# A change to a kernel

A Trainium2 kernel in Tile for eight cores. Each change is traced through the code before it is run; then its result is given, and at the end why.

## The inputs

From the reference program:

~~~python
kernel_name = 'mk_xattn_seq_d2_seqx_r4_f9a3ee'
~~~

The reference program's inputs, by name, type and shape, before any split over the cores:

~~~text
x: bfloat16 [128, 128, 256]
ctx_1024: bfloat16 [128, 128, 256]
mask_1x1xSxS2_fk1: bfloat16 [1, 1, 128, 128]
mask_Bx1x1xS2_fk0: bfloat16 [128, 1, 1, 128]
L0_xattn_mask: bfloat16 [256, 256]
L0_xattn_wq: bfloat16 [128, 16, 3]
L0_xattn_wk: bfloat16 [128, 16, 3]
L0_xattn_wv: bfloat16 [128, 16, 3]
L0_xattn_gamma: bfloat16 [128]
L0_xattn_beta: bfloat16 [128]
L1_xattn_mha1_wq: bfloat16 [256, 256]
L1_xattn_mha1_bq: bfloat16 [256]
L1_xattn_mha1_wk: bfloat16 [256, 256]
L1_xattn_mha1_bk: bfloat16 [256]
L1_xattn_mha1_wv: bfloat16 [256, 256]
L1_xattn_mha1_bv: bfloat16 [256]
L1_xattn_mha1_wo: bfloat16 [256, 256]
L1_xattn_mha1_bo: bfloat16 [256]
L1_xattn_mha2_wq: bfloat16 [256, 256]
L1_xattn_mha2_bq: bfloat16 [256]
L1_xattn_mha2_wk: bfloat16 [256, 256]
L1_xattn_mha2_bk: bfloat16 [256]
L1_xattn_mha2_wv: bfloat16 [256, 256]
L1_xattn_mha2_bv: bfloat16 [256]
L1_xattn_mha2_wo: bfloat16 [256, 256]
L1_xattn_mha2_bo: bfloat16 [256]
L1_xattn_ffn_w1: bfloat16 [256, 1024]
L1_xattn_ffn_b1: bfloat16 [1024]
L1_xattn_ffn_w2: bfloat16 [1024, 256]
L1_xattn_ffn_b2: bfloat16 [256]
L1_xattn_ln1_g: bfloat16 [256]
L1_xattn_ln1_b: bfloat16 [256]
L1_xattn_ln2_g: bfloat16 [256]
L1_xattn_ln2_b: bfloat16 [256]
L1_xattn_ln3_g: bfloat16 [256]
L1_xattn_ln3_b: bfloat16 [256]
~~~

## The kernel

This version passes the check below.

~~~python
from concourse import bass, mybir
from concourse.masks import make_identity
F32 = mybir.dt.float32
BF = mybir.dt.bfloat16
ACT = mybir.ActivationFunctionType
ALU = mybir.AluOpType
AX = mybir.AxisListType
NU = 8
LAG = 5
SHIFT2 = 30.0
SUM_LO, SUM_HI = 1e-30, 1e30
def input_shard_spec():
    ax = ("core_a", "core_b", "hbm")
    return {
        "x": (ax, None, None),
        "ctx_1024": (ax, None, None),
        "mask_Bx1x1xS2_fk0": (ax, None, None, None),
    }
class NS:
    pass
def bc(ap, n):
    return ap.unsqueeze(1).to_broadcast([128, n, ap.shape[1]])
def load_unit(tc, P, u, ins):
    nc = tc.nc
    ts = []
    for n, src in (("xp", "x"), ("cp", "ctx_1024")):
        t = P.io.tile([128, 2, 258], BF, name=n)
        nc.sync.dma_start(out=t[:, :, 1:257], in_=ins[src][bass.ds(2 * u, 2), :, :].rearrange("b c l -> c b l"))
        nc.gpsimd.tensor_copy(t[:, :, 0:258:257], t[:, :, 2:256:253])
        ts.append(t)
    return ts
def setup_a(tc, ins, P):
    nc = tc.nc
    W = NS()
    W.safe = False
    c = P.const
    m8 = c.tile([128, 8], F32, name="m8")
    nc.gpsimd.memset(m8[:], 1.0)
    nc.gpsimd.affine_select(out=m8[:], in_=m8[:], pattern=[[-16, 8]], compare_op=ALU.is_ge, fill=0.0, base=0, channel_multiplier=1)
    nc.gpsimd.affine_select(out=m8[:], in_=m8[:], pattern=[[16, 8]], compare_op=ALU.is_ge, fill=0.0, base=15, channel_multiplier=-1)
    W.ident = c.tile([128, 128], BF, name="ident")
    make_identity(nc, W.ident[:])
    wc = {}
    for n in ("wq", "wk", "wv"):
        wc[n] = c.tile([128, 16, 3], BF, name="w_c" + n)
        nc.scalar.dma_start(out=wc[n][:], in_=ins["L0_xattn_" + n][:, :, :])
    W.io0 = load_unit(tc, P, 0, ins)
    m0 = c.tile([128, 2, 256], BF, name="w_m0")
    nc.sync.dma_start(out=m0[:], in_=ins["L0_xattn_mask"][:, :].rearrange("(t p) k -> p t k", p=128))
    meo = c.tile([128, 2], F32, name="meo")
    W.me, W.mo = meo[:, 0:1], meo[:, 1:2]
    for n in ("wq", "wk", "wv"):
        wt = c.tile([128, 3, 128], BF, name="ct" + n)
        ps = P.ps.tile([128, 3, 128], BF, name="ps_w", tag="a")
        for t in range(3):
            ex = P.tmp.tile([128, 8, 16], BF, name="ex")
            nc.vector.tensor_tensor(out=ex[:], in0=bc(wc[n][:, :, t], 8), in1=m8[:].unsqueeze(2).to_broadcast([128, 8, 16]), op=ALU.mult)
            nc.tensor.transpose(ps[:, t, :], ex[:].rearrange("p g i -> p (g i)"), W.ident[:])
        nc.vector.tensor_copy(wt[:], ps[:])
        setattr(W, "c" + n, wt)
        if n == "wq":
            nc.vector.tensor_reduce(out=meo[:], in_=m8[:].rearrange("p (g e) -> p e g", e=2), axis=AX.X, op=ALU.add)
    e0 = c.tile([128, 2, 256], BF, name="e0")
    nc.scalar.activation(e0[:], m0[:], ACT.Exp, scale=-1e9)
    W.e0 = e0
    ps = P.ps.tile([128, 2, 128], BF, name="ps_m", tag="a")
    for t in range(2):
        nc.tensor.transpose(ps[:, t, :], e0[:, t, t * 128:(t + 1) * 128], W.ident[:])
    W.e0d = c.tile([128, 2, 128], BF, name="e0d")
    nc.vector.tensor_copy(W.e0d[:], ps[:])
    W.eps = {}
    for e in (1e-5, 1e-6):
        W.eps[e] = c.tile([128, 1], F32, name="eps%d" % len(W.eps))
        nc.vector.memset(W.eps[e][:], e)
    W.onec = c.tile([128, 1], BF, name="onec")
    nc.vector.memset(W.onec[:], 1.0)
    W.va0 = [c.tile([128, 4, 8, 17], BF, name="va0_%d" % i) for i in range(3)]
    W.va1 = [c.tile([128, 2, 16, 17], BF, name="va1_%d" % i) for i in range(3)]
    W.va2 = [c.tile([128, 2, 16, 17], BF, name="va2_%d" % i) for i in range(3)]
    for v in W.va0 + W.va1 + W.va2:
        nc.vector.memset(v[:, :, :, 16:17], 1.0)
    return W
def setup_b(tc, ins, P, W):
    nc = tc.nc
    c = P.const
    def load(name, shape, ap, eng):
        t = c.tile(shape, BF, name="w_" + name)
        eng.dma_start(out=t[:], in_=ap)
        return t
    W.g0 = load("g0", [128, 128], ins["L0_xattn_gamma"][:].unsqueeze(0).to_broadcast([128, 128]), nc.sync)
    W.b0 = load("b0", [128, 128], ins["L0_xattn_beta"][:].unsqueeze(0).to_broadcast([128, 128]), nc.sync)
    for n in ("wk", "wq", "wv", "wo"):
        setattr(W, "mha1" + n, load("mha1" + n, [128, 2, 256], ins["L1_xattn_mha1_" + n][:, :].rearrange("(t p) f -> p t f", p=128), nc.sync))
    rows = c.tile([28, 128], BF, name="vrows")
    names = ["mha1_bq", "mha1_bk", "mha1_bv", "mha2_bq", "mha2_bk", "mha2_bv", "ln1_g", "ln1_b", "ln2_g", "ln2_b"]
    r = 0
    W.col = {}
    for i, n in enumerate(names):
        nc.sync.dma_start(out=rows[r:r + 2, :], in_=ins["L1_xattn_" + n][:].rearrange("(t p) -> t p", p=128))
        W.col[n] = r
        r += 2
    nc.sync.dma_start(out=rows[r:r + 8, :], in_=ins["L1_xattn_ffn_b1"][:].rearrange("(t p) -> t p", p=128))
    W.col["ffn_b1"] = r
    mb = load("mb", [128, 128], ins["mask_1x1xSxS2_fk1"][0, 0, 0:1, :].to_broadcast([128, 128]), nc.sync)
    brow = c.tile([1, 3, 256], BF, name="brow")
    for i, n in enumerate(("mha1_bo", "mha2_bo", "ffn_b2")):
        nc.sync.dma_start(out=brow[:, i, :], in_=ins["L1_xattn_" + n][:].unsqueeze(0))
    m2 = load("m2", [16, 128], ins["mask_Bx1x1xS2_fk0"][:, 0, 0, :], nc.sync)
    for n in ("wk", "wq", "wv", "wo"):
        setattr(W, "mha2" + n, load("mha2" + n, [128, 2, 256], ins["L1_xattn_mha2_" + n][:, :].rearrange("(t p) f -> p t f", p=128), nc.sync))
    W.w1 = load("w1", [128, 2, 1024], ins["L1_xattn_ffn_w1"][:, :].rearrange("(t p) f -> p t f", p=128), nc.sync)
    W.w2 = load("w2", [128, 8, 256], ins["L1_xattn_ffn_w2"][:, :].rearrange("(t p) f -> p t f", p=128), nc.sync)
    W.g3 = load("g3", [128, 256], ins["L1_xattn_ln3_g"][:].unsqueeze(0).to_broadcast([128, 256]), nc.sync)
    W.b3 = load("b3", [128, 256], ins["L1_xattn_ln3_b"][:].unsqueeze(0).to_broadcast([128, 256]), nc.sync)
    ps = P.ps.tile([128, 28], BF, name="ps_v", tag="a")
    nc.tensor.transpose(ps[:], rows[:], W.ident[0:28, 0:28])
    W.cols = c.tile([128, 28], F32, name="cols")
    nc.vector.tensor_copy(W.cols[:], ps[:])
    colsb = c.tile([128, 28], BF, name="colsb")
    nc.vector.tensor_copy(colsb[:], W.cols[:])
    W.ones2 = c.tile([128, 128], BF, name="ones2")
    nc.vector.memset(W.ones2[:], 0.0)
    nc.vector.memset(W.ones2[0:1, :], 1.0)
    W.brows = c.tile([128, 3, 256], BF, name="brows")
    nc.vector.memset(W.brows[:], 0.0)
    for i, k in enumerate(("mha1", "mha2")):
        ps = P.ps.tile([1, 256], F32, name="ps_b", tag="a")
        cv = W.col[k + "_bv"]
        for t in range(2):
            nc.tensor.matmul(ps[:], colsb[:, cv + t:cv + t + 1], getattr(W, k + "wo")[:, t, :], start=(t == 0), stop=(t == 1))
        nc.vector.tensor_tensor(out=W.brows[0:1, i, :], in0=ps[:], in1=brow[:, i, :], op=ALU.add)
    nc.vector.tensor_copy(W.brows[0:1, 2, :], brow[:, 2, :])
    W.rg, W.rb = {}, {}
    for i, n in ((1, "ln1"), (2, "ln2")):
        W.rg[n] = load("rg" + n, [128, 256], ins["L1_xattn_%s_g" % n][:].unsqueeze(0).to_broadcast([128, 256]), nc.sync)
        t = load("rb" + n, [128, 256], ins["L1_xattn_%s_b" % n][:].unsqueeze(0).to_broadcast([128, 256]), nc.sync)
        ps = P.ps.tile([128, 256], F32, name="ps_r", tag="a")
        nc.tensor.matmul(ps[:], W.ones2[:], W.brows[:, i, :], start=True, stop=True)
        W.rb[n] = c.tile([128, 256], BF, name="rbb" + n)
        nc.vector.tensor_tensor(out=W.rb[n][:], in0=ps[:], in1=t[:], op=ALU.add)
    ps = P.ps.tile([128, 16], BF, name="ps_m2", tag="a")
    nc.tensor.transpose(ps[:], m2[:], W.ident[0:16, 0:16])
    W.m2c = c.tile([128, 16], F32, name="m2c")
    nc.vector.tensor_scalar(W.m2c[:], ps[:], -1e9, -SHIFT2, op0=ALU.mult, op1=ALU.add)
    W.mb = mb
    pieces = (-3992977408.0, -7012352.0, -10240.0)
    assert sum(pieces) == -4e9
    pid3 = c.tile([128, 4], F32, name="pid3")
    nc.gpsimd.iota(pid3[:], pattern=[[-32, 4]], base=0, channel_multiplier=1, allow_small_or_imprecise_dtypes=True)
    sel = c.tile([128, 3, 4], F32, name="sel")
    for i in range(3):
        nc.vector.tensor_scalar(sel[:, i, :], pid3[:], float(i), pieces[i], op0=ALU.is_equal, op1=ALU.mult)
    val = c.tile([128, 1], F32, name="val")
    nc.vector.tensor_reduce(out=val[:], in_=sel[:], axis=AX.XY, op=ALU.add)
    W.crow = c.tile([128, 512], BF, name="crow")
    nc.vector.memset(W.crow[:], 1.0)
    nc.vector.tensor_scalar(W.crow[:], W.crow[:], val[:], None, op0=ALU.mult)
    mm = c.tile([128, 1], F32, name="mm")
    nc.vector.tensor_reduce(out=mm[:], in_=mb[:], axis=AX.X, op=ALU.min)
    W.mmb = c.tile([128, 1], F32, name="mmb")
    nc.vector.tensor_scalar(W.mmb[:], mm[:], 1e9, None, op0=ALU.mult)
def rstd_of(nc, P, W, mv, n, eps):
    ln = P.st.tile([128, 4], F32, name="ln")
    nc.scalar.activation(ln[:, 0:n], mv[:, 0:n, 1], ACT.Ln, bias=W.eps[eps][:])
    rs = P.st.tile([128, 4], F32, name="rs")
    nc.scalar.activation(rs[:, 0:n], ln[:, 0:n], ACT.Exp, scale=-0.5)
    return rs
def masked_pair(nc, P, W, qf, shape, tag):
    qe = P.w.tile(shape, BF, name="qe" + tag)
    qo = P.w.tile(shape, BF, name="qo" + tag)
    nc.vector.tensor_scalar(qe[:], qf[:], W.me, None, op0=ALU.mult)
    nc.gpsimd.tensor_scalar(qo[:], qf[:], W.mo, 1.0, op0=ALU.mult, op1=ALU.mult)
    return qe, qo
def rc_of(P, W, u, o):
    if W.safe:
        return P.st.tile([128, 16], F32, name="src")[:]
    return P.rc[:, 96 * u + o:96 * u + o + 16]
def layer0(tc, P, W, u, ins):
    nc = tc.nc
    xp, cp = W.io0 if u is P.u0 else load_unit(tc, P, u, ins)
    psq = P.ps.tile([128, 2, 256], F32, name="psq", tag="a")
    for t in range(3):
        nc.tensor.matmul(psq[:], W.cwq[:, t, :], xp[:, :, t:t + 256], start=(t == 0), stop=(t == 2))
    qf = P.w.tile([128, 2, 256], BF, name="qf0")
    nc.scalar.copy(qf[:], psq[:])
    qe, qo = masked_pair(nc, P, W, qf, [128, 2, 256], "0")
    yield
    psk = P.ps.tile([128, 2, 256], F32, name="psk", tag="a")
    for t in range(3):
        nc.tensor.matmul(psk[:], W.cwk[:, t, :], cp[:, :, t:t + 256], start=(t == 0), stop=(t == 2))
    kf = P.w.tile([128, 2, 256], BF, name="kf0")
    nc.vector.tensor_copy(kf[:], psk[:])
    yield
    psv = P.ps.tile([128, 4, 128], F32, name="psv", tag="a")
    for b in range(2):
        for kt in range(2):
            for t in range(3):
                nc.tensor.matmul(psv[:, b * 2 + kt, :], cp[:, b, kt * 128 + t:kt * 128 + t + 128], W.cwv[:, t, :], start=(t == 0), stop=(t == 2))
    va = W.va0[0 if W.safe else u % 3]
    nc.scalar.copy(va[:, :, :, 0:16], psv[:].rearrange("p k (h d) -> p k h d", d=16))
    yield
    pt0, pt1 = {}, {}
    sc = float(8.0 ** -0.5)
    def scores0(b):
        ss = [P.ps2.tile([128, 2, 512], F32, name="s2", tag="s") for _ in range(2)]
        for e, q in ((0, qe), (1, qo)):
            for g in range(4):
                r = 32 * g
                nc.tensor.matmul(ss[g // 2][:, g % 2, e * 256:(e + 1) * 256], kf[r:r + 32, b, 0:128], q[r:r + 32, b, :], start=True, stop=True)
        for half in range(2):
            p = P.pt.tile([128, 4, 256], BF, name="pt0")
            nc.scalar.activation(p[:].rearrange("p (g e) q -> p g (e q)", g=2), ss[half][:], ACT.Exp, scale=sc)
            nc.gpsimd.tensor_tensor(out=p[:, :, 0:128], in0=p[:, :, 0:128], in1=bc(W.e0d[:, 0, :], 4), op=ALU.mult)
            pt0[b, half] = p
    def scores1():
        ss = [P.ps2.tile([128, 2, 512], F32, name="s2", tag="s") for _ in range(2)]
        for b in range(2):
            for e, q in ((0, qe), (1, qo)):
                for g in range(4):
                    r = 32 * g
                    o = (b * 2 + e) * 128
                    nc.tensor.matmul(ss[g // 2][:, g % 2, o:o + 128], kf[r:r + 32, b, 128:256], q[r:r + 32, b, 128:256], start=True, stop=True)
        for half in range(2):
            p = P.pt.tile([128, 8, 128], BF, name="pt1")
            nc.scalar.activation(p[:].rearrange("p (g e) q -> p g (e q)", g=2), ss[half][:], ACT.Exp, scale=sc)
            (nc.vector if u < 3 else nc.gpsimd).tensor_tensor(out=p[:], in0=p[:], in1=bc(W.e0d[:, 1, :], 8), op=ALU.mult)
            pt1[half] = p
    if not W.safe:
        scores1()
        yield
        yield
        scores0(0)
        yield
        yield
        scores0(1)
        yield
        yield
    psc = P.ps.tile([128, 4, 128], BF, name="psc", tag="a")
    for b in range(2):
        for t in range(2):
            nc.tensor.transpose(psc[:, b * 2 + t, :], cp[:, b, 1 + t * 128:129 + t * 128], W.ident[:])
    cT = P.l.tile([128, 4, 128], BF, name="cT")
    nc.vector.tensor_copy(cT[:], psc[:])
    yield
    xr = P.w.tile([128, 4, 128], F32, name="xr")
    mv = P.st.tile([128, 4, 2], F32, name="mv")
    bs = P.st.tile([128, 4, 6], F32, name="bs")
    for b in range(2):
        po = P.ps.tile([128, 16, 17], F32, name="po", tag="a")
        for qt in range(2):
            for h in range(8):
                if W.safe:
                    r, q = 32 * (h // 2), (qe, qo)[h % 2]
                    pT = safe_head(nc, P, W, q[r:r + 32, b, qt * 128:(qt + 1) * 128], kf[r:r + 32, b, :], W.M0[:, qt, :], sc)
                    for kt in range(2):
                        nc.tensor.matmul(po[:, qt * 8 + h, :], pT[:, kt, :], va[:, b * 2 + kt, h, :], start=(kt == 0), stop=(kt == 1))
                    continue
                half, ge = h // 4, h % 4
                nc.tensor.matmul(po[:, qt * 8 + h, :], pt0[b, half][:, ge, qt * 128:(qt + 1) * 128], va[:, b * 2, h, :], start=True, stop=(qt == 0))
                if qt == 1:
                    nc.tensor.matmul(po[:, qt * 8 + h, :], pt1[half][:, (ge // 2) * 4 + b * 2 + ge % 2, :], va[:, b * 2 + 1, h, :], start=False, stop=True)
        psx = P.ps.tile([128, 2, 128], BF, name="psx", tag="a")
        for qt in range(2):
            nc.tensor.transpose(psx[:, qt, :], xp[:, b, 1 + qt * 128:129 + qt * 128], W.ident[:])
        rc = rc_of(P, W, u, 16 * b)
        nc.vector.reciprocal(rc, po[:, :, 16])
        on = P.w.tile([128, 16, 16], F32, name="on0")
        nc.vector.tensor_tensor(out=on[:], in0=po[:, :, 0:16], in1=rc.unsqueeze(2).to_broadcast([128, 16, 16]), op=ALU.mult)
        nc.vector.tensor_tensor(out=xr[:, 2 * b:2 * b + 2, :], in0=psx[:], in1=on[:].rearrange("p (t h) d -> p t (h d)", t=2), op=ALU.add)
        yield
        for qt in range(2):
            nc.vector.bn_stats(out=bs[:, 2 * b + qt, :], in_=xr[:, 2 * b + qt, :])
        for qt in range(2):
            nc.vector.bn_aggr(out=mv[:, 2 * b + qt, :], in_=bs[:, 2 * b + qt, :])
    yield
    rs = rstd_of(nc, P, W, mv, 4, 1e-5)
    yield
    z = P.w.tile([128, 4, 128], BF, name="z0")
    for i in range(4):
        nc.vector.tensor_scalar(z[:, i, :], xr[:, i, :], mv[:, i, 0:1], rs[:, i:i + 1], op0=ALU.subtract, op1=ALU.mult)
    x1 = P.l.tile([128, 4, 128], BF, name="x1")
    nc.vector.tensor_tensor(out=x1[:], in0=z[:], in1=bc(W.g0[:], 4), op=ALU.mult)
    nc.vector.tensor_tensor(out=x1[:], in0=x1[:], in1=bc(W.b0[:], 4), op=ALU.add)
    return x1, cT
def mha(tc, P, W, u, k, xq, xkv, res=None):
    nc = tc.nc
    first = k == "mha1"
    wq, wk, wv, wo = (getattr(W, k + n) for n in ("wq", "wk", "wv", "wo"))
    xq4 = xq[:].rearrange("p (b t) c -> p b t c", b=2)
    xk4 = xkv[:].rearrange("p (b t) c -> p b t c", b=2)
    def proj(w, x4, bias, name):
        ps = P.ps.tile([128, 2, 2, 128], F32, name="psp", tag="a")
        for t in range(2):
            for dt in range(2):
                nc.tensor.matmul(ps[:, t, :, :], w[:, dt, t * 128:(t + 1) * 128], x4[:, :, dt, :], start=(dt == 0), stop=(dt == 1))
        o = P.w.tile([128, 2, 2, 128], BF, name=name)
        cb = W.col[k + bias]
        nc.vector.tensor_tensor(out=o[:].rearrange("p t b c -> p t (b c)"), in0=ps[:].rearrange("p t b c -> p t (b c)"),
                                in1=W.cols[:, cb:cb + 2].unsqueeze(2).to_broadcast([128, 2, 256]), op=ALU.add)
        return o
    qf = proj(wq, xq4, "_bq", "qf" + k)
    yield
    kf = proj(wk, xk4, "_bk", "kf" + k)
    qe, qo = masked_pair(nc, P, W, qf, [128, 2, 2, 128], k)
    yield
    psv = P.ps.tile([128, 2, 256], F32, name="psv1", tag="a")
    for b in range(2):
        for dt in range(2):
            nc.tensor.matmul(psv[:, b, :], xk4[:, b, dt, :], wv[:, dt, :], start=(dt == 0), stop=(dt == 1))
    if first:
        va = W.va1[0 if W.safe else u % 3]
        nc.scalar.copy(va[:, :, :, 0:16], psv[:].rearrange("p b (h d) -> p b h d", d=16))
    else:
        va = W.va2[0 if W.safe else u % 3]
        nc.scalar.copy(va[:, :, :, 0:16], psv[:].rearrange("p b (h d) -> p b h d", d=16))
    yield
    ats = []
    for b in range(2):
        pts = []
        if not W.safe:
            ss = [P.ps2.tile([128, 2, 512], F32, name="s2", tag="s") for _ in range(2)]
            if first:
                for g in range(4):
                    r = 32 * g
                    nc.tensor.matmul(ss[g // 2][:, g % 2, :], W.mb[r:r + 3, :], W.crow[r:r + 3, :], start=True, stop=False)
            for t in range(2):
                for e, q in ((0, qe), (1, qo)):
                    for g in range(4):
                        r = 32 * g
                        o = (t * 2 + e) * 128
                        nc.tensor.matmul(ss[g // 2][:, g % 2, o:o + 128], kf[r:r + 32, t, b, :], q[r:r + 32, t, b, :], start=not first, stop=(not first or (t == 1 and e == 1)))
            bias = W.mmb[:] if first else W.m2c[:, 2 * u + b:2 * u + b + 1]
            for half in range(2):
                p = P.pt.tile([128, 2, 4, 128], BF, name="ptm")
                nc.scalar.activation(p[:].rearrange("p g e q -> p g (e q)"), ss[half][:], ACT.Exp, scale=0.25, bias=bias)
                pts.append(p)
            yield
            yield
        po = P.ps.tile([128, 16, 17], F32, name="po1", tag="a")
        for h in range(16):
            t, g, e = h // 8, (h % 8) // 2, h % 2
            if W.safe:
                r, q = 32 * g, (qe, qo)[e]
                pT = safe_head(nc, P, W, q[r:r + 32, t, b, :], kf[r:r + 32, t, b, :], (W.M1 if first else W.M2[b])[:], 0.25)
                nc.tensor.matmul(po[:, h, :], pT[:, 0, :], va[:, b, h, :], start=True, stop=True)
                continue
            nc.tensor.matmul(po[:, h, :], pts[g // 2][:, g % 2, t * 2 + e, :], va[:, b, h, :], start=True, stop=True)
        rc = rc_of(P, W, u, (32 if first else 64) + 16 * b)
        nc.vector.reciprocal(rc, po[:, :, 16])
        at = P.w.tile([128, 16, 16], BF, name="at" + k)
        nc.vector.tensor_tensor(out=at[:], in0=po[:, :, 0:16], in1=rc.unsqueeze(2).to_broadcast([128, 16, 16]), op=ALU.mult)
        ats.append(at)
    yield
    psT = P.ps.tile([128, 4, 128], BF, name="psT", tag="a")
    for b in range(2):
        for t in range(2):
            nc.tensor.transpose(psT[:, b * 2 + t, :], ats[b][:, 8 * t:8 * t + 8, :].rearrange("p h d -> p (h d)"), W.ident[:])
    aT = P.w.tile([128, 4, 128], BF, name="aT" + k)
    nc.vector.tensor_copy(aT[:], psT[:])
    yield
    psy = P.ps.tile([128, 2, 256], F32, name="psy", tag="a")
    for b in range(2):
        if first:
            nc.tensor.matmul(psy[:, b, :], W.ones2[:], W.brows[:, 0, :], start=True, stop=False)
            for t in range(2):
                nc.tensor.matmul(psy[:, b, t * 128:(t + 1) * 128], xq[:, b * 2 + t, :], W.ident[:], start=False, stop=False)
        for t in range(2):
            nc.tensor.matmul(psy[:, b, :], aT[:, b * 2 + t, :], wo[:, t, :], start=(not first and t == 0), stop=(t == 1))
    z = yield from norm(tc, P, W, psy, "1" if first else "2", res)
    yield
    name = "ln1" if first else "ln2"
    psz = P.ps.tile([128, 2, 2, 128], BF, name="psz", tag="a")
    for b in range(2):
        for t in range(2):
            nc.tensor.transpose(psz[:, b, t, :], z[:, b, t * 128:(t + 1) * 128], W.ident[:])
    o = P.l.tile([128, 4, 128], BF, name="o" + name)
    o4 = o[:].rearrange("p (b t) c -> p b t c", b=2)
    cg, cb = W.col[name + "_g"], W.col[name + "_b"]
    for t in range(2):
        nc.vector.tensor_scalar(o4[:, :, t, :], psz[:, :, t, :], W.cols[:, cg + t:cg + t + 1], W.cols[:, cb + t:cb + t + 1], op0=ALU.mult, op1=ALU.add)
    rn = P.l.tile([128, 2, 256], BF, name="r" + name, bufs=3)
    nc.gpsimd.tensor_tensor(out=rn[:], in0=z[:], in1=bc(W.rg[name][:], 2), op=ALU.mult)
    nc.gpsimd.tensor_tensor(out=rn[:], in0=rn[:], in1=bc(W.rb[name][:], 2), op=ALU.add)
    return o, rn
def norm(tc, P, W, psy, tag, r):
    nc = tc.nc
    ys = P.w.tile([128, 2, 256], F32, name="ys")
    if r is None:
        nc.scalar.copy(ys[:], psy[:])
    else:
        nc.vector.tensor_tensor(out=ys[:], in0=psy[:], in1=r[:], op=ALU.add)
    yield
    bs = P.st.tile([128, 4, 6], F32, name="bs")
    mv = P.st.tile([128, 4, 2], F32, name="mv")
    for b in range(2):
        nc.vector.bn_stats(out=bs[:, b, :], in_=ys[:, b, :])
    for b in range(2):
        nc.vector.bn_aggr(out=mv[:, b, :], in_=bs[:, b, :])
    yield
    rs = rstd_of(nc, P, W, mv, 2, 1e-6)
    yield
    z = P.w.tile([128, 2, 256], BF, name="z" + tag)
    for b in range(2):
        nc.vector.tensor_scalar(z[:, b, :], ys[:, b, :], mv[:, b, 0:1], rs[:, b:b + 1], op0=ALU.subtract, op1=ALU.mult)
    return z
def ffn(tc, P, W, u, x2, r):
    nc = tc.nc
    x4 = x2[:].rearrange("p (b t) c -> p b t c", b=2)
    hT = P.w.tile([128, 8, 2, 128], BF, name="hT")
    cb = W.col["ffn_b1"]
    for mp in range(4):
        ps = P.ps.tile([128, 2, 2, 128], F32, name="psh", tag="a")
        for i in range(2):
            m = 2 * mp + i
            for dt in range(2):
                nc.tensor.matmul(ps[:, i, :, :], W.w1[:, dt, m * 128:(m + 1) * 128], x4[:, :, dt, :], start=(dt == 0), stop=(dt == 1))
        for i in range(2):
            m = 2 * mp + i
            if W.safe or u >= 4 or mp % 2 == 0:
                nc.scalar.activation(hT[:, m, :, :], ps[:, i, :, :], ACT.Relu, bias=W.cols[:, cb + m:cb + m + 1])
            else:
                nc.vector.tensor_scalar(hT[:, m, :, :], ps[:, i, :, :], W.cols[:, cb + m:cb + m + 1], 0.0, op0=ALU.add, op1=ALU.max)
        yield
    psy = P.ps.tile([128, 2, 256], F32, name="psy", tag="a")
    for b in range(2):
        for m in range(8):
            nc.tensor.matmul(psy[:, b, :], hT[:, m, b, :], W.w2[:, m, :], start=(m == 0), stop=(m == 7))
    z = yield from norm(tc, P, W, psy, "3", r)
    yield
    ot = P.w.tile([128, 514], BF, name="ofin")
    o = ot[:, 0:512].rearrange("p (b l) -> p b l", b=2)
    eng = nc.vector if W.safe or u == NU - 1 else nc.gpsimd
    eng.tensor_tensor(out=o, in0=z[:], in1=bc(W.g3[:], 2), op=ALU.mult)
    eng.tensor_tensor(out=o, in0=o, in1=bc(W.b3[:], 2), op=ALU.add)
    return ot
def send(tc, P, u, o, out):
    nc = tc.nc
    n = o.shape[1]
    every = P.ev.tile([128, 8, n], BF, name="every%d" % n, tag="e")
    with tc.collective(replica_groups=[list(range(8))], shared_outs=[every[:]], sems=1, stream=u) as cc:
        (recv,) = cc.sems
        inc = cc.remote_dma_broadcast_einops(every[:], o, remote_sem=recv, repeat="R p f -> S p R f")
        cc.wait_inc(recv, inc, acquire=[every[:]])
    dst = out[:, :, :].rearrange("(r n) c l -> n c r l", r=8)
    for b in range(2):
        nc.sync.dma_start(out=dst[2 * u + b], in_=every[:, :, b * 256:(b + 1) * 256])
    return every
def good_parts(tc, P, W, ins, dst):
    nc = tc.nc
    n = 96 * NU
    ok = P.const.tile([128, 8], F32, name="okc")
    j0 = P.tmp.tile([128, 128], BF, name="j0")
    nc.vector.tensor_scalar(j0[:], W.e0[:, 0, 128:256], 0.0, 0.0, op0=ALU.is_equal, op1=ALU.add, accum_out=ok[:, 0:1])
    nc.vector.tensor_scalar(j0[:], W.e0[:, 1, 0:128], 1.0, 0.0, op0=ALU.is_equal, op1=ALU.add, accum_out=ok[:, 1:2])
    mf = P.const.tile([128, 128], BF, name="w_mf")
    nc.sync.dma_start(out=mf[:], in_=ins["mask_1x1xSxS2_fk1"][0, 0, :, :])
    nc.vector.scalar_tensor_tensor(j0[:], mf[:], 1.0, W.mb[:], op0=ALU.mult, op1=ALU.is_equal, accum_out=ok[:, 2:3])
    junk = P.tmp.tile([128, n], F32, name="junkr")
    nc.vector.tensor_scalar(junk[:], P.rc[:], 1.0 / SUM_HI, 0.0, op0=ALU.is_ge, op1=ALU.add, accum_out=ok[:, 3:4])
    nc.vector.tensor_scalar(junk[:], P.rc[:], 1.0 / SUM_LO, 0.0, op0=ALU.is_le, op1=ALU.add, accum_out=ok[:, 4:5])
    tot = P.st.tile([128, 1], F32, name="tot")
    nc.vector.tensor_reduce(out=tot[:], in_=ok[:, 0:5], axis=AX.X, op=ALU.add)
    nc.vector.tensor_scalar(dst, tot[:].to_broadcast([128, 2]), float(2 * n + 3 * 128), None, op0=ALU.is_equal)
def good_count(tc, P, W, parts):
    nc = tc.nc
    ps = P.ps.tile([1, 8], F32, name="ps_g", tag="a")
    nc.tensor.matmul(ps[:], W.onec[:], parts, start=True, stop=True)
    sm = P.st.tile([1, 1], F32, name="sm")
    nc.vector.tensor_reduce(out=sm[:], in_=ps[:], axis=AX.X, op=ALU.add)
    cnt = P.const.tile([1, 1], mybir.dt.int32, name="cnt")
    nc.vector.tensor_copy(cnt[:], sm[:])
    return cnt
def safe_head(nc, P, W, q, k, mask, scale):
    n = k.shape[1]
    s = P.ps.tile([128, n], F32, name="ss", tag="s")
    nc.tensor.matmul(s[:], q, k, start=True, stop=True)
    lg = P.w.tile([128, n], F32, name="lg")
    nc.vector.scalar_tensor_tensor(lg[:], s[:], scale, mask, op0=ALU.mult, op1=ALU.add)
    mx = P.st.tile([128, 1], F32, name="mx")
    nc.vector.tensor_reduce(out=mx[:], in_=lg[:], axis=AX.X, op=ALU.max)
    nc.vector.tensor_scalar(lg[:], lg[:], mx[:], None, op0=ALU.subtract)
    p = P.w.tile([128, n], BF, name="sp")
    nc.scalar.activation(p[:], lg[:], ACT.Exp)
    pT = P.ps.tile([128, n // 128, 128], BF, name="spT", tag="t")
    for t in range(n // 128):
        nc.tensor.transpose(pT[:, t, :], p[:, t * 128:(t + 1) * 128], W.ident[:])
    o = P.w.tile([128, n // 128, 128], BF, name="pTs")
    nc.vector.tensor_copy(o[:], pT[:])
    return o
def safe_pass(tc, P, W, ins, out):
    nc = tc.nc
    W.safe = True
    W.M0 = P.const.tile([128, 2, 256], F32, name="M0")
    W.M1 = P.const.tile([128, 128], F32, name="M1")
    t0 = P.w.tile([128, 2, 256], BF, name="t0")
    nc.sync.dma_start(out=t0[:], in_=ins["L0_xattn_mask"][:, :].rearrange("(t p) k -> p t k", p=128))
    nc.vector.tensor_scalar(W.M0[:], t0[:], -1e9, None, op0=ALU.mult)
    t1 = P.w.tile([128, 128], BF, name="t1")
    nc.sync.dma_start(out=t1[:], in_=ins["mask_1x1xSxS2_fk1"][0, 0, :, :])
    nc.vector.tensor_scalar(W.M1[:], t1[:], -1e9, None, op0=ALU.mult)
    res = P.const.tile([128, 2 * NU, 256], BF, name="res")
    with tc.For_i(0, NU, 1) as i:
        W.M2 = []
        for b in range(2):
            t2 = P.w.tile([128, 128], BF, name="t2")
            nc.sync.dma_start(out=t2[:], in_=ins["mask_Bx1x1xS2_fk0"][bass.ds(2 * i + b, 1), 0, 0, :].to_broadcast([128, 128]))
            m = P.w.tile([128, 128], F32, name="M2")
            nc.vector.tensor_scalar(m[:], t2[:], -1e9, None, op0=ALU.mult)
            W.M2.append(m)
        g = body(tc, P, W, i, ins)
        try:
            while True:
                next(g)
        except StopIteration as e:
            nc.vector.tensor_copy(res[:, bass.ds(2 * i, 2), :], e.value[:, 0:512].rearrange("p (b l) -> p b l", b=2))
    for u in range(NU):
        send(tc, P, u, res[:, 2 * u:2 * u + 2, :].rearrange("p b l -> p (b l)"), out)
def unit(tc, P, W, u, ins, out):
    o = yield from body(tc, P, W, u, ins)
    yield
    last = u == NU - 1
    if last:
        good_parts(tc, P, W, ins, o[:, 512:514])
    every = send(tc, P, u, o[:] if last else o[:, 0:512], out)
    if last:
        P.cnt = good_count(tc, P, W, every[:, :, 512])
def body(tc, P, W, u, ins):
    x1, cT = yield from layer0(tc, P, W, u, ins)
    yield
    o1, r1 = yield from mha(tc, P, W, u, "mha1", x1, x1)
    yield
    o2, r2 = yield from mha(tc, P, W, u, "mha2", o1, cT, r1)
    yield
    return (yield from ffn(tc, P, W, u, o2, r2))
def run(gens, lag, at_step):
    live, step = [], 0
    gens = list(gens)
    while gens or live:
        if step in at_step:
            at_step[step]()
        if gens and step % lag == 0:
            live.append(gens.pop(0))
        for g in list(live):
            try:
                next(g)
            except StopIteration:
                live.remove(g)
        step += 1
def kernel(tc, ins, outs):
    nc = tc.nc
    P = NS()
    with tc.sbuf_pool(name="const", bufs=1) as P.const:
        with (
            tc.sbuf_pool(name="tmp", bufs=2) as P.tmp,
            tc.sbuf_pool(name="io", bufs=4) as P.io,
            tc.sbuf_pool(name="w", bufs=2) as P.w,
            tc.sbuf_pool(name="l", bufs=4) as P.l,
            tc.sbuf_pool(name="st", bufs=12) as P.st,
            tc.sbuf_pool(name="pt", bufs=6) as P.pt,
            tc.sbuf_pool(name="ev", bufs=3) as P.ev,
            tc.psum_pool(name="ps", bufs=4) as P.ps,
            tc.psum_pool(name="ps2", bufs=2) as P.ps2,
        ):
            P.rc = P.const.tile([128, 96 * NU], F32, name="rcs")
            nc.scalar.preload_act_table_set("natural_log_exp_and_others")
            P.u0 = 0
            W = setup_a(tc, ins, P)
            gens = [unit(tc, P, W, u, ins, outs[0]) for u in range(NU)]
            with tc.manual_schedule(engines={mybir.EngineType.PE}):
                run(gens, LAG, {4: lambda: setup_b(tc, ins, P, W)})
        good = nc.values_load(P.cnt[:], min_val=0, max_val=1024)
        with tc.If(good < 1024):
            with (
                tc.sbuf_pool(name="s_const", bufs=1) as P.const,
                tc.sbuf_pool(name="s_io", bufs=1) as P.io,
                tc.sbuf_pool(name="s_w", bufs=1) as P.w,
                tc.sbuf_pool(name="s_l", bufs=2) as P.l,
                tc.sbuf_pool(name="s_st", bufs=4) as P.st,
                tc.sbuf_pool(name="s_ev", bufs=2) as P.ev,
                tc.psum_pool(name="s_ps", bufs=2) as P.ps,
            ):
                P.u0 = None
                safe_pass(tc, P, W, ins, outs[0])
~~~

## The check

Each version is built for the chip and then run in the instruction-level simulator with its race detector on. The run must end, and the outputs must be finite and agree with the reference within bounds. A version can fail by a data race, a semaphore race, a deadlock, NaN or inf, wrong values, a read of memory that it has not written, or a refusal by the build. The simulator fills memory that was never written with NaN and refuses most reads of bytes that still belong to an earlier tile. Tile gives a tile its slot at its first write; tiles of one tag take their slots in the order in which the code first writes them, while other ready work may be reordered; a deadlock over slots is found when the kernel is built.

## Change 1, to the kernel above

~~~diff
--- before.py
+++ after.py
@@ -6,7 +6,9 @@
 ALU = mybir.AluOpType
 AX = mybir.AxisListType
 NU = 8
-LAG = 5
+LIVE = 6
+STAGGER = 4
+GAP = 2000
 SHIFT2 = 30.0
 SUM_LO, SUM_HI = 1e-30, 1e30
 def input_shard_spec():
@@ -44,7 +46,7 @@
     for n in ("wq", "wk", "wv"):
         wc[n] = c.tile([128, 16, 3], BF, name="w_c" + n)
         nc.scalar.dma_start(out=wc[n][:], in_=ins["L0_xattn_" + n][:, :, :])
-    W.io0 = load_unit(tc, P, 0, ins)
+    P.io_next = load_unit(tc, P, 0, ins)
     m0 = c.tile([128, 2, 256], BF, name="w_m0")
     nc.sync.dma_start(out=m0[:], in_=ins["L0_xattn_mask"][:, :].rearrange("(t p) k -> p t k", p=128))
     meo = c.tile([128, 2], F32, name="meo")
@@ -112,6 +114,15 @@
     W.w2 = load("w2", [128, 8, 256], ins["L1_xattn_ffn_w2"][:, :].rearrange("(t p) f -> p t f", p=128), nc.sync)
     W.g3 = load("g3", [128, 256], ins["L1_xattn_ln3_g"][:].unsqueeze(0).to_broadcast([128, 256]), nc.sync)
     W.b3 = load("b3", [128, 256], ins["L1_xattn_ln3_b"][:].unsqueeze(0).to_broadcast([128, 256]), nc.sync)
+    W.rg, W.rbl = {}, {}
+    for n in ("ln1", "ln2"):
+        W.rg[n] = load("rg" + n, [128, 256], ins["L1_xattn_%s_g" % n][:].unsqueeze(0).to_broadcast([128, 256]), nc.sync)
+        W.rbl[n] = load("rb" + n, [128, 256], ins["L1_xattn_%s_b" % n][:].unsqueeze(0).to_broadcast([128, 256]), nc.sync)
+    W.late = rows, brow, m2, mb
+def setup_c(tc, P, W, ins):
+    nc = tc.nc
+    c = P.const
+    rows, brow, m2, mb = W.late
     ps = P.ps.tile([128, 28], BF, name="ps_v", tag="a")
     nc.tensor.transpose(ps[:], rows[:], W.ident[0:28, 0:28])
     W.cols = c.tile([128, 28], F32, name="cols")
@@ -130,10 +141,9 @@
             nc.tensor.matmul(ps[:], colsb[:, cv + t:cv + t + 1], getattr(W, k + "wo")[:, t, :], start=(t == 0), stop=(t == 1))
         nc.vector.tensor_tensor(out=W.brows[0:1, i, :], in0=ps[:], in1=brow[:, i, :], op=ALU.add)
     nc.vector.tensor_copy(W.brows[0:1, 2, :], brow[:, 2, :])
-    W.rg, W.rb = {}, {}
+    W.rb = {}
     for i, n in ((1, "ln1"), (2, "ln2")):
-        W.rg[n] = load("rg" + n, [128, 256], ins["L1_xattn_%s_g" % n][:].unsqueeze(0).to_broadcast([128, 256]), nc.sync)
-        t = load("rb" + n, [128, 256], ins["L1_xattn_%s_b" % n][:].unsqueeze(0).to_broadcast([128, 256]), nc.sync)
+        t = W.rbl[n]
         ps = P.ps.tile([128, 256], F32, name="ps_r", tag="a")
         nc.tensor.matmul(ps[:], W.ones2[:], W.brows[:, i, :], start=True, stop=True)
         W.rb[n] = c.tile([128, 256], BF, name="rbb" + n)
@@ -177,20 +187,27 @@
     return P.rc[:, 96 * u + o:96 * u + o + 16]
 def layer0(tc, P, W, u, ins):
     nc = tc.nc
-    xp, cp = W.io0 if u is P.u0 else load_unit(tc, P, u, ins)
+    if W.safe:
+        xp, cp = load_unit(tc, P, u, ins)
+    else:
+        xp, cp = P.io_next
+        if u + 1 < NU:
+            P.io_next = load_unit(tc, P, u + 1, ins)
+        if u == 0:
+            setup_b(tc, ins, P, W)
     psq = P.ps.tile([128, 2, 256], F32, name="psq", tag="a")
     for t in range(3):
         nc.tensor.matmul(psq[:], W.cwq[:, t, :], xp[:, :, t:t + 256], start=(t == 0), stop=(t == 2))
     qf = P.w.tile([128, 2, 256], BF, name="qf0")
     nc.scalar.copy(qf[:], psq[:])
     qe, qo = masked_pair(nc, P, W, qf, [128, 2, 256], "0")
-    yield
+    yield 800, 0, "N"
     psk = P.ps.tile([128, 2, 256], F32, name="psk", tag="a")
     for t in range(3):
         nc.tensor.matmul(psk[:], W.cwk[:, t, :], cp[:, :, t:t + 256], start=(t == 0), stop=(t == 2))
     kf = P.w.tile([128, 2, 256], BF, name="kf0")
     nc.vector.tensor_copy(kf[:], psk[:])
-    yield
+    yield 800, 0, "N"
     psv = P.ps.tile([128, 4, 128], F32, name="psv", tag="a")
     for b in range(2):
         for kt in range(2):
@@ -198,7 +215,7 @@
                 nc.tensor.matmul(psv[:, b * 2 + kt, :], cp[:, b, kt * 128 + t:kt * 128 + t + 128], W.cwv[:, t, :], start=(t == 0), stop=(t == 2))
     va = W.va0[0 if W.safe else u % 3]
     nc.scalar.copy(va[:, :, :, 0:16], psv[:].rearrange("p k (h d) -> p k h d", d=16))
-    yield
+    yield 850, 2000, "S"
     pt0, pt1 = {}, {}
     sc = float(8.0 ** -0.5)
     def scores0(b):
@@ -227,21 +244,18 @@
             pt1[half] = p
     if not W.safe:
         scores1()
-        yield
-        yield
+        yield 800, 0, "S"
         scores0(0)
-        yield
-        yield
+        yield 1000, 0, "S"
         scores0(1)
-        yield
-        yield
+        yield 1000, 500, "N"
     psc = P.ps.tile([128, 4, 128], BF, name="psc", tag="a")
     for b in range(2):
         for t in range(2):
             nc.tensor.transpose(psc[:, b * 2 + t, :], cp[:, b, 1 + t * 128:129 + t * 128], W.ident[:])
     cT = P.l.tile([128, 4, 128], BF, name="cT")
     nc.vector.tensor_copy(cT[:], psc[:])
-    yield
+    yield 300, 3000, "N"
     xr = P.w.tile([128, 4, 128], F32, name="xr")
     mv = P.st.tile([128, 4, 2], F32, name="mv")
     bs = P.st.tile([128, 4, 6], F32, name="bs")
@@ -267,14 +281,13 @@
         on = P.w.tile([128, 16, 16], F32, name="on0")
         nc.vector.tensor_tensor(out=on[:], in0=po[:, :, 0:16], in1=rc.unsqueeze(2).to_broadcast([128, 16, 16]), op=ALU.mult)
         nc.vector.tensor_tensor(out=xr[:, 2 * b:2 * b + 2, :], in0=psx[:], in1=on[:].rearrange("p (t h) d -> p t (h d)", t=2), op=ALU.add)
-        yield
         for qt in range(2):
             nc.vector.bn_stats(out=bs[:, 2 * b + qt, :], in_=xr[:, 2 * b + qt, :])
         for qt in range(2):
             nc.vector.bn_aggr(out=mv[:, 2 * b + qt, :], in_=bs[:, 2 * b + qt, :])
-    yield
+        if b == 0:
+            yield 850, 1000, "N"
     rs = rstd_of(nc, P, W, mv, 4, 1e-5)
-    yield
     z = P.w.tile([128, 4, 128], BF, name="z0")
     for i in range(4):
         nc.vector.tensor_scalar(z[:, i, :], xr[:, i, :], mv[:, i, 0:1], rs[:, i:i + 1], op0=ALU.subtract, op1=ALU.mult)
@@ -299,10 +312,10 @@
                                 in1=W.cols[:, cb:cb + 2].unsqueeze(2).to_broadcast([128, 2, 256]), op=ALU.add)
         return o
     qf = proj(wq, xq4, "_bq", "qf" + k)
-    yield
+    yield 550, 0, "N"
     kf = proj(wk, xk4, "_bk", "kf" + k)
     qe, qo = masked_pair(nc, P, W, qf, [128, 2, 2, 128], k)
-    yield
+    yield 550, 0, "N"
     psv = P.ps.tile([128, 2, 256], F32, name="psv1", tag="a")
     for b in range(2):
         for dt in range(2):
@@ -313,8 +326,8 @@
     else:
         va = W.va2[0 if W.safe else u % 3]
         nc.scalar.copy(va[:, :, :, 0:16], psv[:].rearrange("p b (h d) -> p b h d", d=16))
-    yield
-    ats = []
+    yield 550, 2500, "S"
+    ats, ptss = [], []
     for b in range(2):
         pts = []
         if not W.safe:
@@ -334,8 +347,10 @@
                 p = P.pt.tile([128, 2, 4, 128], BF, name="ptm")
                 nc.scalar.activation(p[:].rearrange("p g e q -> p g (e q)"), ss[half][:], ACT.Exp, scale=0.25, bias=bias)
                 pts.append(p)
-            yield
-            yield
+            yield (1000 if first else 700), (0 if b == 0 else 500), ("S" if b == 0 else "N")
+        ptss.append(pts)
+    for b in range(2):
+        pts = ptss[b]
         po = P.ps.tile([128, 16, 17], F32, name="po1", tag="a")
         for h in range(16):
             t, g, e = h // 8, (h % 8) // 2, h % 2
@@ -350,14 +365,14 @@
         at = P.w.tile([128, 16, 16], BF, name="at" + k)
         nc.vector.tensor_tensor(out=at[:], in0=po[:, :, 0:16], in1=rc.unsqueeze(2).to_broadcast([128, 16, 16]), op=ALU.mult)
         ats.append(at)
-    yield
+        yield 500, (1500 if b == 0 else 1800), "N"
     psT = P.ps.tile([128, 4, 128], BF, name="psT", tag="a")
     for b in range(2):
         for t in range(2):
             nc.tensor.transpose(psT[:, b * 2 + t, :], ats[b][:, 8 * t:8 * t + 8, :].rearrange("p h d -> p (h d)"), W.ident[:])
     aT = P.w.tile([128, 4, 128], BF, name="aT" + k)
     nc.vector.tensor_copy(aT[:], psT[:])
-    yield
+    yield 300, 1000, "N"
     psy = P.ps.tile([128, 2, 256], F32, name="psy", tag="a")
     for b in range(2):
         if first:
@@ -366,8 +381,8 @@
                 nc.tensor.matmul(psy[:, b, t * 128:(t + 1) * 128], xq[:, b * 2 + t, :], W.ident[:], start=False, stop=False)
         for t in range(2):
             nc.tensor.matmul(psy[:, b, :], aT[:, b * 2 + t, :], wo[:, t, :], start=(not first and t == 0), stop=(t == 1))
-    z = yield from norm(tc, P, W, psy, "1" if first else "2", res)
-    yield
+    z = norm(tc, P, W, psy, "1" if first else "2", res)
+    yield (1100 if first else 550), 5000, "N"
     name = "ln1" if first else "ln2"
     psz = P.ps.tile([128, 2, 2, 128], BF, name="psz", tag="a")
     for b in range(2):
@@ -389,16 +404,13 @@
         nc.scalar.copy(ys[:], psy[:])
     else:
         nc.vector.tensor_tensor(out=ys[:], in0=psy[:], in1=r[:], op=ALU.add)
-    yield
     bs = P.st.tile([128, 4, 6], F32, name="bs")
     mv = P.st.tile([128, 4, 2], F32, name="mv")
     for b in range(2):
         nc.vector.bn_stats(out=bs[:, b, :], in_=ys[:, b, :])
     for b in range(2):
         nc.vector.bn_aggr(out=mv[:, b, :], in_=bs[:, b, :])
-    yield
     rs = rstd_of(nc, P, W, mv, 2, 1e-6)
-    yield
     z = P.w.tile([128, 2, 256], BF, name="z" + tag)
     for b in range(2):
         nc.vector.tensor_scalar(z[:, b, :], ys[:, b, :], mv[:, b, 0:1], rs[:, b:b + 1], op0=ALU.subtract, op1=ALU.mult)
@@ -420,13 +432,12 @@
                 nc.scalar.activation(hT[:, m, :, :], ps[:, i, :, :], ACT.Relu, bias=W.cols[:, cb + m:cb + m + 1])
             else:
                 nc.vector.tensor_scalar(hT[:, m, :, :], ps[:, i, :, :], W.cols[:, cb + m:cb + m + 1], 0.0, op0=ALU.add, op1=ALU.max)
-        yield
+        yield 550, (0 if mp < 3 else 1500), "N"
     psy = P.ps.tile([128, 2, 256], F32, name="psy", tag="a")
     for b in range(2):
         for m in range(8):
             nc.tensor.matmul(psy[:, b, :], hT[:, m, b, :], W.w2[:, m, :], start=(m == 0), stop=(m == 7))
-    z = yield from norm(tc, P, W, psy, "3", r)
-    yield
+    z = norm(tc, P, W, psy, "3", r)
     ot = P.w.tile([128, 514], BF, name="ofin")
     o = ot[:, 0:512].rearrange("p (b l) -> p b l", b=2)
     eng = nc.vector if W.safe or u == NU - 1 else nc.gpsimd
@@ -517,7 +528,6 @@
         send(tc, P, u, res[:, 2 * u:2 * u + 2, :].rearrange("p b l -> p (b l)"), out)
 def unit(tc, P, W, u, ins, out):
     o = yield from body(tc, P, W, u, ins)
-    yield
     last = u == NU - 1
     if last:
         good_parts(tc, P, W, ins, o[:, 512:514])
@@ -526,26 +536,38 @@
         P.cnt = good_count(tc, P, W, every[:, :, 512])
 def body(tc, P, W, u, ins):
     x1, cT = yield from layer0(tc, P, W, u, ins)
-    yield
+    yield 850, 6000, "N"
+    if not W.safe and u == 0:
+        setup_c(tc, P, W, ins)
     o1, r1 = yield from mha(tc, P, W, u, "mha1", x1, x1)
-    yield
+    yield 300, 1500, "N"
     o2, r2 = yield from mha(tc, P, W, u, "mha2", o1, cT, r1)
-    yield
+    yield 300, 1500, "N"
     return (yield from ffn(tc, P, W, u, o2, r2))
-def run(gens, lag, at_step):
-    live, step = [], 0
-    gens = list(gens)
-    while gens or live:
-        if step in at_step:
-            at_step[step]()
-        if gens and step % lag == 0:
-            live.append(gens.pop(0))
-        for g in list(live):
-            try:
-                next(g)
-            except StopIteration:
-                live.remove(g)
-        step += 1
+def run(gens):
+    wait = [dict(g=g, u=u, n=0, ready=0, kind="N") for u, g in enumerate(gens)]
+    live, t, scores = [], 0, -GAP
+    while wait or live:
+        while wait and len(live) < LIVE:
+            wait[0]["ready"] = t
+            live.append(wait.pop(0))
+        def when(c):
+            return max(c["ready"], scores + GAP) if c["kind"] == "S" else c["ready"]
+        ready = [c for c in live if when(c) <= t]
+        if not ready:
+            t = min(when(c) for c in live)
+            continue
+        c = min(ready, key=lambda c: (c["kind"] != "S", c["n"] + STAGGER * c["u"]))
+        try:
+            cost, lat, kind = next(c["g"])
+        except StopIteration:
+            live.remove(c)
+            t += 2200
+            continue
+        t += cost
+        if c["kind"] == "S":
+            scores = t
+        c.update(n=c["n"] + 1, ready=t + lat, kind=kind)
 def kernel(tc, ins, outs):
     nc = tc.nc
     P = NS()
@@ -563,11 +585,10 @@
         ):
             P.rc = P.const.tile([128, 96 * NU], F32, name="rcs")
             nc.scalar.preload_act_table_set("natural_log_exp_and_others")
-            P.u0 = 0
             W = setup_a(tc, ins, P)
             gens = [unit(tc, P, W, u, ins, outs[0]) for u in range(NU)]
             with tc.manual_schedule(engines={mybir.EngineType.PE}):
-                run(gens, LAG, {4: lambda: setup_b(tc, ins, P, W)})
+                run(gens)
         good = nc.values_load(P.cnt[:], min_val=0, max_val=1024)
         with tc.If(good < 1024):
             with (
@@ -579,5 +600,4 @@
                 tc.sbuf_pool(name="s_ev", bufs=2) as P.ev,
                 tc.psum_pool(name="s_ps", bufs=2) as P.ps,
             ):
-                P.u0 = None
                 safe_pass(tc, P, W, ins, outs[0])
~~~

### Trace

**Step 1. The diff, hunk by hunk.**
- Constants: `LAG` becomes `LIVE = 6`, `STAGGER = 4`, `GAP = 2000`.
- `setup_a`: the unit 0 tiles go to `P.io_next` (pool `io`, tags `xp` and `cp`, `bufs=4`).
- `setup_b`/`setup_c`: the loads are split from the PE and DVE preparation, with `W.late` and `W.rbl` carrying tiles over. `W.rg` moves to `setup_b`.
- `layer0` entry: unit u takes `P.io_next`, then loads unit u+1. Unit 0 calls `setup_b`.
- `layer0`, `mha`, `norm`, `ffn`: yields become (cost, latency, kind) or vanish. In `mha`, both score halves now precede both `po1` halves, so four `ptm` tiles are live.
- `unit`, `body`: yields change, and `setup_c` runs ahead of unit 0's `mha1`.
- `run`: a simulated clock picks the next unit among six live ones. This fixes the traced order, and with `manual_schedule(engines={mybir.EngineType.PE})` the PE order.
- `kernel`: `P.u0` is removed.

**Step 2. New names: are they set before the first read?**
`W.late` holds `rows, brow, m2, mb`, assigned at the end of `setup_b`, which unit 0's first step calls. `setup_c` unpacks it at unit 0's step n=9. `W.cols`, `W.rb`, `W.m2c`, `W.mmb` and `W.crow` are written in `setup_c` and first needed in `mha`. Any other unit's `mha` must come after unit 0's n=9, which the order below makes likely. `W.rg` and `W.rbl` are filled in `setup_b`. `P.u0` has no reader left. In the safe pass `if W.safe:` loads directly, and `safe_pass` only discards yielded tuples. `norm` is no longer a generator, since all three yields are gone, and both callers drop `yield from`. These names hold.

**Step 3. Step numbers of one unit.**
Counting `next` calls: n0 `psq`, n1 `psk`, n2 `psv` and the write of `va0`, n3 `scores1`, n4 `scores0(0)`, n5 `scores0(1)`, n6 `psc`, n7 `po` and `psx` of b=0, n8 `po` and `psx` of b=1, n9 the first projection of `mha1`. The tuple after n2 is `850, 2000, "S"`; after n3 `800, 0, "S"`; after n4 `1000, 0, "S"`; after n5 `1000, 500, "N"`.

**Step 4. The scheduler by hand.**
All six units enter `live` at t=0 with `ready` 0. S steps that are ready go first; otherwise the smallest `n + STAGGER * u`.
- t=0: u0 n0, n1, n2, to t=2450. u0's n3 is ready at 4450.
- t=2450: u1 n0, n1, n2, to t=4900. u1's n3 is ready at 6900.
- t=4900: u0 n3, to 5700. `scores`=5700, so the next S is at 7700.
- t=5700: u2 n0, n1, n2, to 8150. u2's n3 is ready at 10150.
- t=8150: S candidates u0 (key 4) and u1 (key 7). u0 n4 runs, to 9150. The next S is at 11150.
- t=9150: only u3, u4 and u5 are ready. u3 (key 12) runs n0 to 9950, n1 to 10750, n2 to 11600.
- t=11600: S candidates u0 (5), u1 (7), u2 (11). u0 n5 runs, to 12600. u0's n6 is ready at 13100; the next S is at 14600.
- t=12600: u0 is not ready, u1, u2 and u3 are held by `GAP`, so u4 (key 16) runs n0.

At that point u0 has not traced n6, n7 or n8.

**Step 5. Does `io` with four slots cover this order?**
`load_unit` calls in code order: unit 0 in `setup_a`, unit 1 at u0 n0, unit 2 at u1 n0, unit 3 at u2 n0, unit 4 at u3 n0. The fifth `xp` tile needs a slot of `P.io ... bufs=4`. Tiles of a tag are first written in code order, so units 0 to 3 hold the four slots.

Unit 4's `nc.sync.dma_start(out=t[:, :, 1:257], ...)` must wait until an `xp` slot is released. A slot is released only after all accessors of its tile. The last accessors of unit 0's `xp` are `nc.tensor.transpose(psx[:, qt, :], xp[:, b, 1 + qt * 128:...], W.ident[:])` at u0 n7 and n8. The other three holders, units 1 to 3, reach their own `psx` later still: u1, u2 and u3 are all only at n3.

**Step 6. Who waits for unit 4's load on the PE?**
u4 n0 at t=12600 issues `nc.tensor.matmul(psq[:], W.cwq[:, t, :], xp[:, :, t:t + 256], ...)` with unit 4's `xp`. It reads bytes that the blocked DMA must bring. Under the manual schedule the PE takes its instructions as traced, so u0's n7 and n8 stand behind this matmul.

The Trainium skill's TensorE page says matmuls start and complete in program order and that only LDWEIGHTS is pulled ahead; a PE transpose is itself a matmul. The hardware therefore cannot lift the `psx` transpose over the stalled `psq`. The cycle is: `psq` of u4 waits for the DMA of `xp` 4, which waits for a release of `xp` 0, which waits for `psx` of u0, which waits behind `psq` of u4. The `cp` tag has the same shape, released by `psc` at n6, and units 0 to 3 have none traced either.

Could a spare slot exist? `load_unit` is the only user of `P.io` and names its tiles `xp` and `cp` with no `bufs` override. There is none.

**Step 7. Did the old order avoid this?**
With `LAG = 5`, unit 4 began at step 20, when unit 0 had made 20 `next` calls. Its old `layer0` reached both `psx` groups within about 12 calls. The release came earlier in PE order there; the new clock loses that spacing.

**Step 8. `va0` rotation.**
Three buffers, `W.va0[... u % 3]`, are plain constants. u3 n2 (t=10750) writes `va0[0]` before u0's `po` matmuls at n7 are traced. The dependency follows trace order, so u0 would multiply its probabilities with unit 3's values. No line orders it otherwise. This is a second fault, finite and wrong, reachable only if the build got through.

**Step 9. Other slots before t=12600.**
`kf0` (`bufs=2`) of u2 waits for u0 n5, so `psk` of u2 stays in PSUM tag `a`. u3's `psk` waits likewise for u1. With `psq` and `psv` of u3 that makes at most four slots, and u0 n5 can be reached. The first closed cycle is thus the `io` one.

**Step 10. Weighing.**
The `io` cycle follows from slot counts and a fixed PE order on every schedule, and slot deadlocks are found while building. The `va0` overwrite would appear only in values, after a run. The forecast is a deadlock over the `xp`/`cp` slots, met at build.

Verdict before the run: it deadlocks (chance of passing: 3 in 100).

### Result

The version deadlocked.

~~~text
concourse.bass_interp.DeadlockException: Deadlock detected!
Tile every512_4036 (needed by I-4038, InstRemoteDMABroadcastHostgenTriggerAnt from kernel.py::451) is waiting for a slot of tag 'e' of pool 'ev' (bufs=3); all of that tag's slots are held by every512_2524, every512_3179, every512_3489.
Tile xp_424 (needed by I-425, InstDMACopy from kernel.py::30) is waiting for a slot of tag 'xp' (without tag= or offset=, a tile's tag is its name) of pool 'io' (bufs=4); all of that tag's slots are held by xp_141, xp_220, xp_312, xp_372.
Tile cp_427 (needed by I-428, InstDMACopy from kernel.py::30) is waiting for a slot of tag 'cp' (without tag= or offset=, a tile's tag is its name) of pool 'io' (bufs=4); all of that tag's slots are held by cp_144, cp_223, cp_315, cp_375.
Tile qe0_436 (needed by I-438, InstTensorScalarPtr from kernel.py::181) is waiting for a slot of tag 'qe0' (without tag= or offset=, a tile's tag is its name) of pool 'w' (bufs=2); all of that tag's slots are held by qe0_324, qe0_384.
Tile qo0_437 (needed by I-439, InstTensorScalarPtr from kernel.py::182) is waiting for a slot of tag 'qo0' (without tag= or offset=, a tile's tag is its name) of pool 'w' (bufs=2); all of that tag's slots are held by qo0_325, qo0_385.
Tile kf0_444 (needed by I-445, InstTensorCopy from kernel.py::209) is waiting for a slot of tag 'kf0' (without tag= or offset=, a tile's tag is its name) of pool 'w' (bufs=2); all of that tag's slots are held by kf0_332, kf0_392.
If the tiles on a line above must be live at the same time, raise bufs= for their tag or give some of them another tag.
Core 0, ins I-426, InstTensorCopy from kernel.py::31 deadlocked waiting for instruction I-425, InstDMACopy from kernel.py::30 to complete in instruction I-426
Core 0, ins I-429, InstTensorCopy from kernel.py::31 deadlocked waiting for instruction I-428, InstDMACopy from kernel.py::30 to complete in instruction I-429
[cut]
~~~

## Trying a fix

Steps 5 and 6 found it: xp_424 and cp_427 are unit 4's loads, and the holders, xp_141 to xp_372 and cp_144 to cp_375, belong to units 0 to 3. A repair must bound how far a unit is traced ahead, which also cures step 8's va0.

~~~diff
--- before.py
+++ after.py
@@ -239,5 +239,5 @@
                     nc.tensor.matmul(ss[g // 2][:, g % 2, o:o + 128], kf[r:r + 32, b, 128:256], q[r:r + 32, b, 128:256], start=True, stop=True)
         for half in range(2):
-            p = P.pt.tile([128, 8, 128], BF, name="pt1")
+            p = P.pt.tile([128, 8, 128], BF, name="pt1", bufs=4)
             nc.scalar.activation(p[:].rearrange("p (g e) q -> p g (e q)", g=2), ss[half][:], ACT.Exp, scale=sc)
             (nc.vector if u < 3 else nc.gpsimd).tensor_tensor(out=p[:], in0=p[:], in1=bc(W.e0d[:, 1, :], 8), op=ALU.mult)
@@ -345,5 +345,5 @@
             bias = W.mmb[:] if first else W.m2c[:, 2 * u + b:2 * u + b + 1]
             for half in range(2):
-                p = P.pt.tile([128, 2, 4, 128], BF, name="ptm")
+                p = P.pt.tile([128, 2, 4, 128], BF, name="ptm", bufs=8)
                 nc.scalar.activation(p[:].rearrange("p g e q -> p g (e q)"), ss[half][:], ACT.Exp, scale=0.25, bias=bias)
                 pts.append(p)
@@ -554,7 +554,8 @@
         def when(c):
             return max(c["ready"], scores + GAP) if c["kind"] == "S" else c["ready"]
-        ready = [c for c in live if when(c) <= t]
+        able = [c for i, c in enumerate(live) if i == 0 or live[i - 1]["n"] > c["n"] + STAGGER]
+        ready = [c for c in able if when(c) <= t]
         if not ready:
-            t = min(when(c) for c in live)
+            t = min(when(c) for c in able)
             continue
         c = min(ready, key=lambda c: (c["kind"] != "S", c["n"] + STAGGER * c["u"]))
~~~

Step n of a unit now follows step n+4 of its predecessor, so at most three xp tiles live, cT needs four, and va0 is rewritten after its reader. Two units, one in mha1 and one in mha2, can hold eight ptm tiles; pt1 needs at most four, so the space total stays. The oldest unit is never barred. The remaining risk is a miscounted lifetime or a fault in the collectives that the deadlock hid. Chance of passing: 84 in 100.

The patched version passed the check.

The pass confirms that bounding the trace order removes the deadlock; it was not run on a chip. The patch cures the fault and gives up some freedom: a unit that is ready may be held by its predecessor, even where slots are free. "A repair must bound how far a unit is traced ahead" is too strong: more `io` slots and more `va0` buffers are another place to try, though no such version was run. The `pt1` and `ptm` hunks are not proven alone.

## Why change 1 failed

A tile's slot comes free only after its last reader, and with the PE in traced order that reader must not stand behind work that needs the slot. The rule comes from slot allocation together with `manual_schedule`. Before the change, `LAG = 5` started unit 4 twenty calls after unit 0, whose `psx` groups were traced by then. The `cp` wait is a consequence: unit 0's `psc` is traced at 13400, ahead of unit 4's `psk` at 13700, but behind the stuck `psq`. The `ev` wait is likely downstream too; its `bufs=3` also stands in the first kernel, which passes.

On a chip. The build stops while the instructions are being ordered, so no program exists and nothing reaches a chip.

The trace in hindsight. The forecast of change 1 was right. Steps 4 to 6 decided it. One sentence of step 6 does not hold: `cp` does not have the same shape at unit 4, because its first PE reader there is `psk` at n1, traced after unit 0's `psc` at n6. That wait closes no cycle of its own. Step 2 left open whether another unit's `mha` could precede `setup_c` ("likely"); in the patched version the gate between neighbours rules it out.

The first result settles step 9: `kf0_392`, unit 2's tile by order, holds a slot, so unit 0's scores were passed. Step 8's `va0` overwrite was never run. In the failing order it follows from the code. In the patched version unit 3's n2 follows unit 0's n14, well after the `po` matmuls at n7 and n8, and the values passed.

To carry over. When a change replaces a fixed lag by a scheduler that picks among live units, replay its clock and, for each tag, at the point where PE work that needs a new tile is traced, count the earlier tiles whose last reader is still untraced on a fixed-order PE. Include prefetched tiles; a cycle closes if the earlier tiles fill all `bufs` slots.
